# A change to a kernel

A Trainium2 kernel in Tile for eight cores. Each change is traced through the code before it is run; then its result is given, and at the end why.

## The inputs

From the reference program:

~~~python
kernel_name = 'mk_flamingo_gated_d1_seqx_r4_3bbf6c'
~~~

The reference program's inputs, by name, type and shape, before any split over the cores:

~~~text
x: bfloat16 [16, 256, 256]
ctx_1024: bfloat16 [16, 256, 256]
g_xattn: bfloat16 [1]
g_ffn: bfloat16 [1]
L0_xattn_Wq: bfloat16 [256, 256]
L0_xattn_bq: bfloat16 [256]
L0_xattn_Wk: bfloat16 [256, 256]
L0_xattn_bk: bfloat16 [256]
L0_xattn_Wv: bfloat16 [256, 256]
L0_xattn_bv: bfloat16 [256]
L0_xattn_Wo: bfloat16 [256, 256]
L0_xattn_bo: bfloat16 [256]
L0_ffn_w_router: bfloat16 [256, 8]
L0_ffn_w1: bfloat16 [8, 256, 512]
L0_ffn_w3: bfloat16 [8, 256, 512]
L0_ffn_w2: bfloat16 [8, 512, 256]
L0_ffn_ws1: bfloat16 [256, 512]
L0_ffn_ws3: bfloat16 [256, 512]
L0_ffn_ws2: bfloat16 [512, 256]
~~~

## The kernel

This version passes the check below.

~~~python
from concourse import mybir
import concourse.bass as bass
dt = mybir.dt
AF = mybir.ActivationFunctionType
ALU = mybir.AluOpType
AX = mybir.AxisListType
BF, F32 = dt.bfloat16, dt.float32
CAP = 96.0
UNSAFE_SQ = (4.0 * 60.0) ** 2
def input_shard_spec():
    ax = ("core_a", "core_b", "hbm")
    return {"x": (ax, None, None), "ctx_1024": (ax, None, None)}
def kernel(tc, ins, outs):
    nc = tc.nc
    x, ctx, out = ins["x"], ins["ctx_1024"], outs[0]
    w = {k[3:]: v for k, v in ins.items() if k.startswith("L0_")}
    with (
        tc.sbuf_pool(name="cst", bufs=1) as C,
        tc.sbuf_pool(name="wk", bufs=3) as W,
        tc.psum_pool(name="ps2", bufs=2) as P2,
        tc.psum_pool(name="ps3", bufs=3) as P3,
        tc.psum_pool(name="ps1", bufs=1) as P1,
    ):
        ones = C.tile([128, 128], BF, name="ones")
        nc.vector.memset(ones[:], 1.0)
        zrow = C.tile([128, 512], BF, name="zrow")
        nc.vector.memset(zrow[:], 0.0)
        ident = C.tile([128, 128], BF, name="ident")
        nc.gpsimd.affine_select(out=ident[:], in_=ones[:], compare_op=ALU.is_equal, fill=0.0, base=0,
                                pattern=[[-1, 128]], channel_multiplier=1)
        mhalf = C.tile([128, 2], F32, name="mhalf")
        nc.vector.memset(mhalf[:], -0.5)
        wn = {nm: C.tile([128, 2, 256], BF, name=nm + "_n") for nm in ("Wk", "Wq", "Wv", "Wo")}
        x_sb = C.tile([128, 2, 2, 256], BF, name="x_sb")
        c_sb = C.tile([128, 2, 2, 256], BF, name="c_sb")
        def ldw(eng, nm):
            eng.dma_start(out=wn[nm][:], in_=w["xattn_" + nm][:, :].rearrange("(t p) d -> p t d", p=128))
        def ldc(eng, b):
            eng.dma_start(out=c_sb[:, b], in_=ctx[b].rearrange("(t p) d -> p t d", p=128))
        def ldx(eng, g):
            eng.dma_start(out=x_sb[:, g], in_=x[:, g * 128:(g + 1) * 128, :].rearrange("b p d -> p b d"))
        bqr = C.tile([1, 256], BF, name="bqr")
        bvb = C.tile([128, 256], BF, name="bvb")
        bob = C.tile([128, 256], BF, name="bob")
        gx = C.tile([128, 2], BF, name="gx")
        wr = C.tile([128, 2, 8], BF, name="wr")
        ldx(nc.sync, 0)
        ldc(nc.scalar, 0)
        ldw(nc.sync, "Wk")
        ldw(nc.scalar, "Wq")
        warm = C.tile([128, 2], F32, name="warm")
        nc.scalar.activation(warm[:], mhalf[:], AF.Exp)
        nc.sync.dma_start(out=bqr[:], in_=w["xattn_bq"][None, :])
        ldw(nc.sync, "Wv")
        nc.sync.dma_start(out=bvb[:], in_=w["xattn_bv"][None, :].to_broadcast([128, 256]))
        ldc(nc.sync, 1)
        ldx(nc.sync, 1)
        nc.sync.dma_start(out=gx[:, 0:1], in_=ins["g_xattn"][None, :].to_broadcast([128, 1]))
        nc.sync.dma_start(out=gx[:, 1:2], in_=ins["g_ffn"][None, :].to_broadcast([128, 1]))
        ldw(nc.sync, "Wo")
        nc.sync.dma_start(out=bob[:], in_=w["xattn_bo"][None, :].to_broadcast([128, 256]))
        nc.sync.dma_start(out=wr[:], in_=w["ffn_w_router"][:, :].rearrange("(k p) e -> p k e", p=128))
        ws1 = C.tile([128, 2, 512], BF, name="ws1")
        ws3 = C.tile([128, 2, 512], BF, name="ws3")
        ws2 = C.tile([128, 4, 256], BF, name="ws2")
        nc.sync.dma_start(out=ws1[:], in_=w["ffn_ws1"][:, :].rearrange("(k p) h -> p k h", p=128))
        nc.sync.dma_start(out=ws3[:], in_=w["ffn_ws3"][:, :].rearrange("(k p) h -> p k h", p=128))
        nc.sync.dma_start(out=ws2[:], in_=w["ffn_ws2"][:, :].rearrange("(k p) d -> p k d", p=128))
        w1 = C.tile([128, 8, 2, 512], BF, name="w1")
        w3 = C.tile([128, 8, 2, 512], BF, name="w3")
        w2 = C.tile([128, 8, 4, 256], BF, name="w2")
        for e in range(8):
            nc.sync.dma_start(out=w1[:, e], in_=w["ffn_w1"][e].rearrange("(k p) h -> p k h", p=128))
            nc.sync.dma_start(out=w3[:, e], in_=w["ffn_w3"][e].rearrange("(k p) h -> p k h", p=128))
            nc.sync.dma_start(out=w2[:, e], in_=w["ffn_w2"][e].rearrange("(k p) d -> p k d", p=128))
        pm = P1.tile([128, 512], F32, name="pm", tag="o")
        def warm_pe(n, cols=512):
            for _ in range(n):
                nc.tensor.matmul(pm[:, 0:cols], ones[:], zrow[:, 0:cols], start=True, stop=True)
        warm_pe(6)
        V = C.tile([128, 2, 2, 16, 17], BF, name="V")
        nc.gpsimd.memset(V[:, :, :, :, 16:17], 1.0)
        hb = C.tile([128, 8], BF, name="hb")
        with nc.allow_low_precision("sums of zeros and a single one"):
            nc.vector.tensor_reduce(hb[:], ident[:].rearrange("p (j d) -> p j d", d=16), axis=AX.X, op=ALU.add)
        mcol = C.tile([128, 2], F32, name="mcol")
        nc.vector.tensor_reduce(mcol[:], hb[:].rearrange("p (i r) -> p r i", r=2), axis=AX.X, op=ALU.add)
        ltri = C.tile([128, 128], BF, name="ltri")
        nc.gpsimd.affine_select(out=ltri[:], in_=ones[:], compare_op=ALU.is_gt, fill=0.0, base=0,
                                pattern=[[1, 128]], channel_multiplier=-1)
        iota1 = C.tile([128, 128], BF, name="iota1")
        nc.gpsimd.iota(iota1[:], pattern=[[1, 128]], base=1, channel_multiplier=0, allow_small_or_imprecise_dtypes=True)
        bcol = C.tile([128, 2], F32, name="bcol")
        tg = C.tile([128, 2], F32, name="tg")
        def tr(dst, src):
            nc.tensor.transpose(dst, src, ident[:])
        def copy(eng, dst, src):
            if eng == "a":
                nc.scalar.copy(dst, src)
            else:
                nc.vector.tensor_copy(dst, src)
        def wT(nm, eng, scale=None, P=P3, tag="m"):
            t = C.tile([128, 2, 256], BF, name=nm + "_T")
            pt = P.tile([128, 2, 2, 128], BF, name="pt", tag=tag)
            for k in range(2):
                for r in range(2):
                    tr(pt[:, k, r, :], wn[nm][:, r, k * 128:(k + 1) * 128])
            if scale is not None:
                nc.vector.tensor_scalar(t[:], pt[:].rearrange("p k r f -> p k (r f)"), scale, None, ALU.mult)
            else:
                copy(eng, t[:], pt[:].rearrange("p k r f -> p k (r f)"))
            return t
        def transT(srcs, dst, eng):
            pt = P3.tile([128, 2, 2, 128], BF, name="pt", tag="m")
            for i, s in enumerate(srcs):
                for k in range(2):
                    tr(pt[:, k, i, :], s[:, k * 128:(k + 1) * 128])
            copy(eng, dst, pt[:].rearrange("p k r f -> p k (r f)"))
        def layernorm(src, dst, eng=None):
            n = src.shape[1]
            st = W.tile([128, n, 6], F32, name="st", tag="st")
            mv = W.tile([128, n, 2], F32, name="mv", tag="mv")
            for i in range(n):
                nc.vector.bn_stats(st[:, i, :], src[:, i, :])
                nc.vector.bn_aggr(mv[:, i, :], st[:, i, :])
            ve = W.tile([128, n], F32, name="ve", tag="ve")
            nc.vector.tensor_scalar(ve[:], mv[:, :, 1], 1e-5, None, ALU.add)
            rs = W.tile([128, n], F32, name="rs", tag="rs")
            nc.gpsimd.tensor_tensor(rs[:], ve[:], mhalf[:, 0:n], ALU.pow)
            for i in range(n):
                (eng or nc.vector).tensor_scalar(dst[:, i, :], src[:, i, :], mv[:, i, 0:1], rs[:, i:i + 1], ALU.subtract, ALU.mult)
        kT = C.tile([128, 2, 2, 256], BF, name="kT")
        qr = C.tile([128, 2, 2, 256], BF, name="qr")
        qT = C.tile([128, 2, 2, 2, 2, 128], BF, name="qT")
        xn = C.tile([128, 2, 2, 256], BF, name="xn")
        cT = C.tile([128, 2, 2, 256], BF, name="cT")
        xnT = C.tile([128, 2, 2, 256], BF, name="xnT")
        def kproj(b, h, eng):
            pp = P3.tile([128, 256], F32, name="pp", tag="m")
            for k in range(2):
                nc.tensor.matmul(pp[:], wkT[:, k, h * 128:(h + 1) * 128], cT[:, b, k, :], start=k == 0, stop=k == 1)
            copy(eng, kT[:, b, h], pp[:])
        def vproj(b):
            pp = P3.tile([128, 2, 256], F32, name="pp", tag="m")
            for t in range(2):
                for k in range(2):
                    nc.tensor.matmul(pp[:, t, :], cT[:, b, k, t * 128:(t + 1) * 128], wvT[:, k, :], start=k == 0, stop=k == 1)
            for t in range(2):
                nc.vector.tensor_tensor(V[:, b, t, :, 0:16], pp[:, t].rearrange("p (h d) -> p h d", d=16),
                                        bvb[:].rearrange("p (h d) -> p h d", d=16), ALU.add)
        def xtrans(g, bs, eng):
            n = len(bs)
            pt = P3.tile([128, 2, n * 128], BF, name="pt", tag="m")
            for i, b in enumerate(bs):
                for k in range(2):
                    tr(pt[:, k, i * 128:(i + 1) * 128], xn[:, g, b, k * 128:(k + 1) * 128])
            copy(eng, xnT[:, g, :, bs[0] * 128:(bs[0] + n) * 128], pt[:])
        def qproj(g, bs, h, eng):
            n = len(bs) * 128
            cols = slice(bs[0] * 128, bs[0] * 128 + n)
            pp = P3.tile([128, n], F32, name="pp", tag="m")
            for k in range(2):
                nc.tensor.matmul(pp[:], wqT[:, k, h * 128:(h + 1) * 128], xnT[:, g, k, cols], start=k == 0, stop=k == 1)
            if eng == "a":
                nc.scalar.activation(qr[:, g, h, cols], pp[:], AF.Identity, bias=bcol[:, h:h + 1])
            else:
                nc.vector.tensor_scalar(qr[:, g, h, cols], pp[:], bcol[:, h:h + 1], None, ALU.add)
            for par in range(2):
                nc.vector.tensor_scalar(qT[:, g, par, h].rearrange("p b t -> p (b t)")[:, cols], qr[:, g, h, cols],
                                        mcol[:, par:par + 1], None, ALU.mult)
        x2 = C.tile([128, 2, 2, 256], F32, name="x2")
        xb = C.tile([128, 2, 2, 256], F32, name="xb")
        xn2 = C.tile([128, 2, 2, 256], BF, name="xn2")
        xn2T = C.tile([128, 2, 2, 256], BF, name="xn2T")
        pos, pTs = {}, {}
        def S(j):
            g, b, h, ip = j // 8, (j // 4) % 2, (j // 2) % 2, 2 * (j % 2)
            ps = P2.tile([128, 2, 2, 2, 128], F32, name="ps", tag="s")
            for kc in range(2):
                for i in range(2):
                    r = 32 * (ip + i)
                    nc.tensor.matmul(ps[:, i, kc], kT[r:r + 32, b, h, kc * 128:(kc + 1) * 128],
                                     qT[r:r + 32, g, :, h, b, :], start=True, stop=True)
            pT = W.tile([128, 2, 2, 2, 128], BF, name="pT", tag="pT", bufs=4)
            nc.scalar.activation(pT[:], ps[:], AF.Exp, scale=0.25)
            pTs[j] = pT
        def PV(j):
            b, h, ip = (j // 4) % 2, (j // 2) % 2, 2 * (j % 2)
            if j % 4 == 0:
                pos[j // 4] = P1.tile([128, 16, 17], F32, name="po", tag="o")
            po, pT = pos[j // 4], pTs[j]
            for i in range(2):
                for par in range(2):
                    hd = h * 8 + 2 * (ip + i) + par
                    for kc in range(2):
                        nc.tensor.matmul(po[:, hd, :], pT[:, i, kc, par, :], V[:, b, kc, hd, :], start=kc == 0, stop=kc == 1)
        ons, oTs = {}, {}
        def norm(u):
            po = pos[u]
            rec = W.tile([128, 16], F32, name="rec", tag="rec")
            nc.vector.reciprocal(rec[:], po[:, :, 16])
            on = W.tile([128, 256], BF, name="on", tag="on")
            nc.vector.tensor_tensor(on[:].rearrange("p (h d) -> p h d", d=16), po[:, :, 0:16],
                                    rec[:].unsqueeze(2).to_broadcast([128, 16, 16]), ALU.mult)
            ons[u] = on
        def post1a(u):
            g, b = u // 2, u % 2
            on = ons[u]
            pt = P3.tile([128, 256], BF, name="pt", tag="m")
            for k in range(2):
                tr(pt[:, k * 128:(k + 1) * 128], on[:, k * 128:(k + 1) * 128])
            oT = W.tile([128, 256], BF, name="oT", tag="oT")
            nc.vector.tensor_copy(oT[:], pt[:])
            oTs[u] = oT
        def post1b(u):
            g, b = u // 2, u % 2
            oT = oTs[u]
            pw = P3.tile([128, 256], F32, name="pw", tag="m")
            for k in range(2):
                nc.tensor.matmul(pw[:], oT[:, k * 128:(k + 1) * 128], woT[:, k, :], start=k == 0, stop=k == 1)
            nc.vector.tensor_tensor(x2[:, g, b, :], pw[:], xb[:, g, b, :], ALU.add)
            layernorm(x2[:, g, b:b + 1, :], xn2[:, g, b:b + 1, :])
        lgs = [C.tile([128, 2, 8], F32, name=f"lg{g}") for g in range(2)]
        def post2(u):
            g, b = u // 2, u % 2
            pt2 = P3.tile([128, 2, 128], BF, name="pt2", tag="m")
            for k in range(2):
                tr(pt2[:, k, :], xn2[:, g, b, k * 128:(k + 1) * 128])
            nc.vector.tensor_copy(xn2T[:, g, :, b * 128:(b + 1) * 128], pt2[:])
            pl = P3.tile([128, 8], F32, name="pl", tag="m")
            for k in range(2):
                nc.tensor.matmul(pl[:], xn2T[:, g, k, b * 128:(b + 1) * 128], wr[:, k, :], start=k == 0, stop=k == 1)
            nc.vector.tensor_copy(lgs[g][:, b, :], pl[:])
        M = C.tile([128, 2, 2, 8], BF, name="M")
        cwb = C.tile([128, 2, 2, 8], BF, name="cwb")
        rks = [C.tile([128, 2, 8], F32, name=f"rk{g}") for g in range(2)]
        cw2 = C.tile([128, 2, 2, 8], F32, name="cw2")
        csort = C.tile([128, 2, 8], F32, name="csort")
        ctop = C.tile([128, 2, 8], F32, name="ctop")
        code = C.tile([1, 2], dt.int32, name="code")
        codes = [None, None]
        frac8 = C.tile([128, 8], F32, name="frac8")
        nc.gpsimd.iota(frac8[:], pattern=[[1, 8]], base=0, channel_multiplier=0, allow_small_or_imprecise_dtypes=True)
        unsafe = C.tile([1, 1], F32, name="unsafe")
        def bounds():
            sqk = C.tile([128, 2, 2, 256], BF, name="sqk")
            sqq = C.tile([128, 2, 2, 256], BF, name="sqq")
            for b in range(2):
                nc.gpsimd.tensor_tensor(sqk[:, b], kT[:, b], kT[:, b], ALU.mult)
            for g in range(2):
                nc.gpsimd.tensor_tensor(sqq[:, g], qr[:, g], qr[:, g], ALU.mult)
            pb = P3.tile([128, 2, 8, 8], F32, name="pb", tag="m")
            for i, sq in enumerate((sqk, sqq)):
                for j in range(8):
                    nc.tensor.matmul(pb[:, i, j, :], sq[:, j // 4, (j // 2) % 2, (j % 2) * 128:(j % 2 + 1) * 128], hb[:], start=True, stop=True)
            mk = W.tile([128, 2], BF, name="mk", tag="mk")
            nc.vector.tensor_reduce(mk[:], pb[:].rearrange("p i j h -> p i (j h)"), axis=AX.X, op=ALU.max)
            pk = P3.tile([1, 2, 128], F32, name="pk", tag="m")
            for i in range(2):
                nc.tensor.matmul(pk[:, i, :], mk[:, i:i + 1], ident[:], start=True, stop=True)
            kk = W.tile([1, 2], F32, name="kk", tag="kk")
            nc.vector.tensor_reduce(kk[:], pk[:], axis=AX.X, op=ALU.max)
            nc.vector.tensor_scalar(unsafe[:], kk[:, 0:1], kk[:, 1:2], UNSAFE_SQ, ALU.mult, ALU.is_gt)
            nc.vector.tensor_scalar(unsafe[:], unsafe[:], 4.0, None, ALU.mult)
        def flags(g):
            pn = P3.tile([128, 8], F32, name="pn", tag="m")
            for b in range(2):
                nc.tensor.matmul(pn[:], ones[:], M[:, g, b, :], start=b == 0, stop=b == 1)
            nc.vector.scalar_tensor_tensor(csort[:, g], frac8[:], 1.0 / 16.0, pn[:], ALU.mult, ALU.add)
            cf = W.tile([1, 9], F32, name="cf", tag="cf")
            nc.vector.tensor_scalar(cf[:, 0:8], csort[0:1, g], CAP + 0.75, None, ALU.is_gt)
            nc.vector.tensor_copy(cf[:, 8:9], unsafe[:])
            cs = W.tile([1, 1], F32, name="cs", tag="cs")
            nc.vector.tensor_reduce(cs[:], cf[:], axis=AX.X, op=ALU.add)
            nc.vector.tensor_copy(code[:, g:g + 1], cs[:])
            codes[g] = nc.values_load(code[0:1, g:g + 1], min_val=0, max_val=12)
        def overflow(g, i):
            nc.vector.max(ctop[:, g], csort[:, g])
            sel = W.tile([128, 8], F32, name="sel", tag="sel")
            nc.vector.tensor_scalar(sel[:], csort[:, g], ctop[:, g, i:i + 1], None, ALU.is_equal)
            tmp = W.tile([128, 2, 8], F32, name="tmp", tag="tmp")
            ei = W.tile([128, 1], F32, name="ei", tag="ei")
            nc.vector.tensor_tensor(tmp[:, 0], sel[:], frac8[:], ALU.mult)
            nc.vector.tensor_reduce(ei[:], tmp[:, 0], axis=AX.X, op=ALU.add)
            eint = W.tile([1, 1], dt.int32, name="eint", tag="eint")
            nc.vector.tensor_copy(eint[:], ei[0:1, :])
            e = nc.tensor.value_load(eint[0:1, 0:1], min_val=0, max_val=7)
            rki = W.tile([128, 2], F32, name="rki", tag="rki")
            cwi = W.tile([128, 2], BF, name="cwi", tag="cwi")
            for src, dst in ((rks[g][:], rki), (cwb[:, g], cwi)):
                nc.vector.tensor_tensor(tmp[:], src, sel[:].unsqueeze(1).to_broadcast([128, 2, 8]), ALU.mult)
                with nc.allow_low_precision("one nonzero term"):
                    nc.vector.tensor_reduce(dst[:], tmp[:], axis=AX.X, op=ALU.add)
            G = W.tile([128, 2, 128], BF, name="Go", tag="Go", bufs=1)
            for t in range(2):
                nc.vector.tensor_scalar(G[:, t], iota1[:], CAP, rki[:, t:t + 1], ALU.add, ALU.is_equal)
            px = P3.tile([128, 2, 128], F32, name="pxo", tag="m")
            for k in range(2):
                for t in range(2):
                    nc.tensor.matmul(px[:, k], xn2[:, g, t, k * 128:(k + 1) * 128], G[:, t], start=t == 0, stop=t == 1)
            xo = W.tile([128, 2, 128], BF, name="xo", tag="xo", bufs=1)
            nc.vector.tensor_copy(xo[:], px[:])
            pc = P3.tile([128, 1], F32, name="pco", tag="m")
            for t in range(2):
                nc.tensor.matmul(pc[:], G[:, t], cwi[:, t:t + 1], start=t == 0, stop=t == 1)
            cs = W.tile([128, 1], F32, name="cso", tag="cso")
            nc.vector.tensor_scalar(cs[:], pc[:], tg3[:, 2:3], None, ALU.mult)
            pg = P3.tile([128, 2, 128], BF, name="pgo", tag="m")
            for t in range(2):
                tr(pg[:, t], G[:, t])
            gt = W.tile([128, 2, 128], BF, name="gto", tag="gto", bufs=1)
            nc.vector.tensor_copy(gt[:], pg[:])
            p = P2.tile([128, 2, 4, 128], F32, name="p", tag="s")
            for wi, wt in enumerate((w1, w3)):
                wf = wt[:].rearrange("p e k h -> p (e k h)")
                for c in range(4):
                    for k in range(2):
                        nc.tensor.matmul(p[:, wi, c], wf[:, bass.ds(e * 1024 + (k * 512 + c * 128), 128)], xo[:, k],
                                         start=k == 0, stop=k == 1)
            h = W.tile([128, 4, 128], BF, name="h", tag="h")
            act_mul(h[:], p[:, 0], p[:, 1], [128, 4, 128], False, None)
            py = P3.tile([128, 256], F32, name="py", tag="m")
            wf = w2[:].rearrange("p e c d -> p (e c d)")
            for c in range(4):
                nc.tensor.matmul(py[:], h[:, c], wf[:, bass.ds(e * 1024 + c * 256, 256)], start=c == 0, stop=c == 3)
            ys = W.tile([128, 256], BF, name="ys", tag="ys")
            nc.vector.tensor_scalar(ys[:], py[:], cs[:], None, ALU.mult)
            for t in range(2):
                nc.tensor.matmul(accs[g][:, t, :], gt[:, t], ys[:], start=False, stop=True, skip_group_check=True)
        def redo(g):
            for b in range(2):
                po = P3.tile([128, 16, 17], F32, name="po", tag="m")
                for hd in range(16):
                    h, i, par = hd // 8, (hd % 8) // 2, hd % 2
                    ps = P2.tile([128, 256], F32, name="psq", tag="s")
                    nc.tensor.matmul(ps[:], qT[32 * i:32 * i + 32, g, par, h, b, :], kT[32 * i:32 * i + 32, b, h, :], start=True, stop=True)
                    mx = W.tile([128, 1], F32, name="mx", tag="mx")
                    nc.vector.tensor_reduce(mx[:], ps[:], axis=AX.X, op=ALU.max)
                    nc.vector.tensor_scalar(mx[:], mx[:], -0.25, None, ALU.mult)
                    pe = W.tile([128, 256], BF, name="pe", tag="on")
                    nc.scalar.activation(pe[:], ps[:], AF.Exp, bias=mx[:], scale=0.25)
                    pt = P3.tile([128, 2, 128], BF, name="pt", tag="m")
                    for k in range(2):
                        tr(pt[:, k], pe[:, k * 128:(k + 1) * 128])
                    pT = W.tile([128, 2, 128], BF, name="pTr", tag="oT")
                    nc.vector.tensor_copy(pT[:], pt[:])
                    for k in range(2):
                        nc.tensor.matmul(po[:, hd, :], pT[:, k], V[:, b, k, hd, :], start=k == 0, stop=k == 1)
                u = 2 * g + b
                pos[u] = po
                norm(u)
                post1a(u)
                post1b(u)
                post2(u)
            route(g)
            nc.vector.tensor_scalar(cw2[:, g], cwb[:, g], tg3[:, 2:3], None, ALU.mult)
            for cp in range(2):
                SG1(g, cp, False)
            SG2(g, accs[g])
            for e in range(8):
                hs = W.tile([128, 4, 256], BF, name="hs", tag="hs")
                for cp in range(2):
                    p = P2.tile([128, 2, 2, 256], F32, name="p", tag="s")
                    for wi, wt in enumerate((w1, w3)):
                        for ci in range(2):
                            c = cp * 2 + ci
                            for k in range(2):
                                nc.tensor.matmul(p[:, wi, ci, :], wt[:, e, k, c * 128:(c + 1) * 128], xn2T[:, g, k, :],
                                                 start=k == 0, stop=k == 1)
                    act_mul(hs[:, cp * 2:cp * 2 + 2, :], p[:, 0], p[:, 1], [128, 2, 256], False, None)
                for t in range(2):
                    py = P3.tile([128, 256], F32, name="py", tag="m")
                    for c in range(4):
                        nc.tensor.matmul(py[:], hs[:, c, t * 128:(t + 1) * 128], w2[:, e, c, :], start=c == 0, stop=c == 3)
                    nc.vector.scalar_tensor_tensor(x2[:, g, t, :], py[:], cw2[:, g, t, e:e + 1], x2[:, g, t, :], ALU.mult, ALU.add)
        def route(g):
            lg = lgs[g]
            m8 = W.tile([128, 2, 8], F32, name="m8", tag="m8")
            for b in range(2):
                nc.vector.max(m8[:, b, :], lg[:, b, :])
            nc.vector.tensor_tensor(M[:, g], lg[:], m8[:, :, 1:2].to_broadcast([128, 2, 8]), ALU.is_ge)
            pr = P3.tile([128, 2, 8], F32, name="pr", tag="m")
            nc.tensor.matmul(pr[:, 0, :], ltri[:], M[:, g, 0, :], start=True, stop=True)
            nc.tensor.matmul(pr[:, 1, :], ltri[:], M[:, g, 1, :], start=True, stop=False)
            nc.tensor.matmul(pr[:, 1, :], ones[:], M[:, g, 0, :], start=False, stop=True)
            df = W.tile([128, 2, 8], F32, name="df", tag="df")
            nc.vector.tensor_tensor(df[:], lg[:], m8[:, :, 0:1].to_broadcast([128, 2, 8]), ALU.subtract)
            ex = W.tile([128, 2, 8], F32, name="ex", tag="ex")
            nc.scalar.activation(ex[:], df[:], AF.Exp)
            rk = rks[g]
            nc.vector.scalar_tensor_tensor(rk[:], pr[:], 1.0, M[:, g], ALU.add, ALU.mult)
            sm = W.tile([128, 2], F32, name="sm", tag="sm")
            nc.vector.tensor_reduce(sm[:], ex[:], axis=AX.X, op=ALU.add)
            rc = W.tile([128, 2], F32, name="rc", tag="rc")
            nc.vector.reciprocal(rc[:], sm[:])
            nc.vector.tensor_tensor(ex[:], ex[:], M[:, g], ALU.mult)
            nc.vector.tensor_tensor(cwb[:, g], ex[:], rc[:].unsqueeze(2).to_broadcast([128, 2, 8]), ALU.mult)
        def act_mul(h_out, p1, p3, shape, tanh_form, scal):
            sl = W.tile(shape, BF, name="sl", tag="sl")
            if tanh_form:
                nc.scalar.activation(sl[:], p1, AF.Tanh, scale=0.5)
                u = W.tile(shape, BF, name="u", tag="u")
                nc.vector.scalar_tensor_tensor(u[:], sl[:], 1.0, p1, ALU.add, ALU.mult)
                sl = u
            else:
                nc.scalar.activation(sl[:], p1, AF.Silu)
            if scal is None:
                nc.vector.tensor_tensor(h_out, p3, sl[:], ALU.mult)
            else:
                nc.vector.scalar_tensor_tensor(h_out, p3, scal, sl[:], ALU.mult, ALU.mult)
        accs, hss = {}, {}
        def SG1(g, cp, tanh_form):
            if cp == 0:
                hss[g] = W.tile([128, 4, 256], BF, name="hs", tag="hs")
            hs = hss[g]
            p = P2.tile([128, 2, 2, 256], F32, name="p", tag="s")
            for wi, wt in enumerate((ws1, ws3)):
                for ci in range(2):
                    c = cp * 2 + ci
                    for k in range(2):
                        nc.tensor.matmul(p[:, wi, ci, :], wt[:, k, c * 128:(c + 1) * 128], xn2T[:, g, k, :],
                                         start=k == 0, stop=k == 1)
            act_mul(hs[:, cp * 2:cp * 2 + 2, :], p[:, 0], p[:, 1], [128, 2, 256], tanh_form, tg3[:, 1:2] if tanh_form else tg3[:, 0:1])
        def SG2(g, acc=None):
            if acc is None:
                acc = (P1 if g else P3).tile([128, 2, 256], F32, name="acc", tag="mo"[g])
                accs[g] = acc
            nc.tensor.matmul(acc[:].rearrange("p a b -> p (a b)"), zrow[0:1, 0:128], zrow[0:1, :], start=True, stop=False, skip_group_check=True)
            hs = hss[g]
            for t in range(2):
                for c in range(4):
                    nc.tensor.matmul(acc[:, t, :], hs[:, c, t * 128:(t + 1) * 128], ws2[:, c, :], start=False, stop=False,
                                     skip_group_check=True)
        Gs = [C.tile([128, 2, 8, 128], BF, name=f"G{g}") for g in range(2)]
        GTs = [C.tile([128, 8, 2, 128], BF, name=f"GT{g}") for g in range(2)]
        xgs = [C.tile([128, 2, 2, 512], BF, name=f"xg{g}") for g in range(2)]
        csls = [C.tile([128, 8], F32, name=f"csl{g}") for g in range(2)]
        def Gbuild(g, hf):
            for e in range(4 * hf, 4 * hf + 4):
                for t in range(2):
                    nc.vector.tensor_scalar(Gs[g][:, t, e, :], iotc[:], rks[g][:, t, e:e + 1], None, ALU.is_equal)
        def gather(g, hf):
            px = P2.tile([128, 2, 512], F32, name="px", tag="s")
            for k in range(2):
                for t in range(2):
                    nc.tensor.matmul(px[:, k, :], xn2[:, g, t, k * 128:(k + 1) * 128],
                                     Gs[g][:, t, 4 * hf:4 * hf + 4, :].rearrange("p e r -> p (e r)"), start=t == 0, stop=t == 1)
                copy("av"[k], xgs[g][:, hf, k], px[:, k])
        def gslot(g, ntanh):
            pc = P3.tile([128, 8], F32, name="pc", tag="m")
            for e in range(8):
                for t in range(2):
                    nc.tensor.matmul(pc[:, e:e + 1], Gs[g][:, t, e, :], cwb[:, g, t, e:e + 1], start=t == 0, stop=t == 1)
            if ntanh:
                nc.vector.tensor_scalar(csls[g][:, 0:ntanh], pc[:, 0:ntanh], tg3[:, 0:1], None, ALU.mult)
            nc.vector.tensor_scalar(csls[g][:, ntanh:8], pc[:, ntanh:8], tg3[:, 2:3], None, ALU.mult)
        def gtrans(g, hf, eng):
            pg = P3.tile([128, 4, 2, 128], BF, name="pg", tag="m")
            for e in range(4):
                for t in range(2):
                    tr(pg[:, e, t, :], Gs[g][:, t, 4 * hf + e, :])
            copy(eng, GTs[g][:, 4 * hf:4 * hf + 4], pg[:])
        hts, yss = {}, {}
        def G1(g, e, tanh_form):
            p = P2.tile([128, 2, 4, 128], F32, name="p", tag="s")
            for wi, wt in enumerate((w1[:, e], w3[:, e])):
                for c in range(4):
                    for k in range(2):
                        nc.tensor.matmul(p[:, wi, c, :], wt[:, k, c * 128:(c + 1) * 128],
                                         xgs[g][:, e // 4, k, (e % 4) * 128:(e % 4 + 1) * 128], start=k == 0, stop=k == 1)
            h = W.tile([128, 4, 128], BF, name="h", tag="h")
            act_mul(h[:], p[:, 0], p[:, 1], [128, 4, 128], tanh_form, None)
            hts[g, e] = h
        def G2(g, e):
            h = hts[g, e]
            py = P3.tile([128, 256], F32, name="py", tag="m")
            for c in range(4):
                nc.tensor.matmul(py[:], h[:, c, :], w2[:, e, c, :], start=c == 0, stop=c == 3)
            ys = W.tile([128, 256], BF, name="ys", tag="ys")
            nc.scalar.mul(ys[:], py[:], csls[g][:, e:e + 1])
            yss[g, e] = ys
        def SC(g, e):
            for t in range(2):
                nc.tensor.matmul(accs[g][:, t, :], GTs[g][:, e, t, :], yss[g, e][:], start=False, stop=e == 7 and t == 1, skip_group_check=True)
        mine = C.tile([128, 2, 2, 256], BF, name="mine")
        every = [C.tile([128, 8, 512], BF, name=f"every{g}") for g in range(2)]
        def finish(g):
            def total():
                nc.vector.tensor_tensor(mine[:, g], accs[g][:], x2[:, g], ALU.add)
            total()
            with tc.If(codes[g] > 0):
                with tc.If(codes[g] > 3) as c:
                    redo(g)
                with c.Else():
                    overflow(g, 0)
                    with tc.If(codes[g] > 1):
                        overflow(g, 1)
                        with tc.If(codes[g] > 2):
                            overflow(g, 2)
                total()
            with tc.collective(replica_groups=[list(range(8))], shared_outs=[every[g][:]], sems=1) as cc:
                (recv,) = cc.sems
                cc.remote_dma_broadcast_einops(every[g][:], mine[:, g].rearrange("p t d -> p (t d)"),
                                               remote_sem=recv, repeat="R p f -> S p R f")
                cc.wait_inc(recv, 16, acquire=[every[g][:]])
            for b in range(2):
                nc.sync.dma_start(out=out[:, g * 128:(g + 1) * 128, :].rearrange("(r b) p d -> b p r d", b=2)[b],
                                  in_=every[g][:].rearrange("p r (b d) -> b p r d", b=2)[b])
        iotc = C.tile([128, 128], BF, name="iotc")
        nc.vector.tensor_scalar(iotc[:], iota1[:], 96.5, None, ALU.is_lt)
        nc.vector.tensor_tensor(iotc[:], iotc[:], iota1[:], ALU.mult)
        nc.vector.tensor_scalar(iotc[:], iotc[:], 0.25, None, ALU.max)
        transT([c_sb[:, 0, t, :] for t in range(2)], cT[:, 0], "a")
        layernorm(x_sb[:, 0, 0:1], xn[:, 0, 0:1])
        wkT = wT("Wk", "v")
        wqT = wT("Wq", "a", P=P2, tag="s")
        xtrans(0, (0,), "v")
        warm_pe(1, 128)
        for h in range(2):
            nc.tensor.matmul(pm[:, h:h + 1], bqr[:, h * 128:(h + 1) * 128], ones[0:1, 0:1], start=True, stop=True)
        nc.vector.tensor_copy(bcol[:], pm[:, 0:2])
        kproj(0, 0, "a")
        wvT = wT("Wv", "v", P=P2, tag="s")
        qproj(0, (0,), 0, "v")
        S(0)
        kproj(0, 1, "a")
        qproj(0, (0,), 1, "v")
        S(1)
        transT([c_sb[:, 1, t, :] for t in range(2)], cT[:, 1], "v")
        layernorm(x_sb[:, 0, 1:2], xn[:, 0, 1:2])
        vproj(0)
        S(2)
        xtrans(0, (1,), "v")
        PV(0)
        kproj(1, 0, "v")
        S(3)
        qproj(0, (1,), 0, "v")
        PV(1)
        kproj(1, 1, "v")
        qproj(0, (1,), 1, "v")
        S(4)
        PV(2)
        vproj(1)
        S(5)
        PV(3)
        norm(0)
        nc.scalar.activation(tg[:], gx[:], AF.Tanh)
        tg3 = C.tile([128, 3], F32, name="tg3")
        for i, s in enumerate((1.0 / 3.0, 1.0 / 6.0, 2.0 / 3.0)):
            nc.gpsimd.tensor_scalar(tg3[:, i:i + 1], tg[:, 1:2], s, None, ALU.mult)
        tbo = C.tile([128, 256], F32, name="tbo")
        nc.gpsimd.tensor_scalar(tbo[:], bob[:], tg[:, 0:1], None, ALU.mult)
        nc.gpsimd.tensor_tensor(xb[:, 0, 0, :], tbo[:], x_sb[:, 0, 0, :], ALU.add)
        woT = wT("Wo", "v", scale=tg[:, 0:1])
        S(6)
        PV(4)
        post1a(0)
        layernorm(x_sb[:, 1], xn[:, 1], nc.gpsimd)
        S(7)
        PV(5)
        post1b(0)
        for g, b in ((0, 1), (1, 0), (1, 1)):
            nc.gpsimd.tensor_tensor(xb[:, g, b, :], tbo[:], x_sb[:, g, b, :], ALU.add)
        xtrans(1, (0, 1), "v")
        PV(6)
        qproj(1, (0, 1), 0, "v")
        qproj(1, (0, 1), 1, "v")
        bounds()
        S(8)
        PV(7)
        norm(1)
        post2(0)
        S(9)
        PV(8)
        post1a(1)
        S(10)
        PV(9)
        post1b(1)
        S(11)
        PV(10)
        post2(1)
        S(12)
        PV(11)
        norm(2)
        route(0)
        SG1(0, 0, True)
        S(13)
        PV(12)
        post1a(2)
        Gbuild(0, 0)
        S(14)
        PV(13)
        post1b(2)
        SG1(0, 1, True)
        Gbuild(0, 1)
        flags(0)
        S(15)
        PV(14)
        post2(2)
        gather(0, 0)
        PV(15)
        norm(3)
        gather(0, 1)
        SG2(0)
        post1a(3)
        NT = 2
        G1(0, 0, True)
        post1b(3)
        gslot(0, NT)
        gtrans(0, 0, "a")
        G1(0, 1, True)
        G2(0, 0)
        post2(3)
        route(1)
        gtrans(0, 1, "a")
        G1(0, 2, NT > 2)
        G2(0, 1)
        SC(0, 0)
        Gbuild(1, 0)
        flags(1)
        for e in range(2, 8):
            if e < 7:
                G1(0, e + 1, False)
            else:
                SG1(1, 0, False)
            if e == 3:
                Gbuild(1, 1)
            G2(0, e)
            SC(0, e - 1)
            if e == 4:
                gather(1, 0)
            if e == 5:
                gather(1, 1)
            if e == 6:
                gslot(1, 0)
        SG1(1, 1, False)
        SC(0, 7)
        finish(0)
        gtrans(1, 0, "v")
        SG2(1)
        gtrans(1, 1, "v")
        G1(1, 0, False)
        for e in range(8):
            if e < 7:
                G1(1, e + 1, False)
            G2(1, e)
            if e > 0:
                SC(1, e - 1)
        SC(1, 7)
        finish(1)
~~~

## The check

Each version is built for the chip and then run in the instruction-level simulator with its race detector on. The run must end, and the outputs must be finite and agree with the reference within bounds. A version can fail by a data race, a semaphore race, a deadlock, NaN or inf, wrong values, a read of memory that it has not written, or a refusal by the build. The simulator fills memory that was never written with NaN and refuses most reads of bytes that still belong to an earlier tile. Tile gives a tile its slot at its first write; tiles of one tag take their slots in the order in which the code first writes them, while other ready work may be reordered; a deadlock over slots is found when the kernel is built. The race detector takes semaphore waits and drains, with what follows from them, as order. Queue order serves between TensorE's matmuls and transposes, except in the row-tile case below; on another engine it does not order a compute instruction's write after an earlier compute instruction's read, whatever the distance. It also counts as data races, when nothing orders them, two engines on one PSUM bank and 32-partition quadrant, reads included; two matmuls from different row tiles of one tiling mode into one bank and quadrant; and two Pool instructions in which different Q7 cores both read or both write the same 16 partitions, the cores being counted from each operand's start partition. A wait on an engine's compute instruction covers its earlier compute instructions. Most reads of SBUF or PSUM bytes last written under another tensor's name are refused, padding included.

## Change 1, to the kernel above

~~~diff
--- before.py
+++ after.py
@@ -60,15 +60,13 @@
         ldw(nc.sync, "Wo")
         nc.sync.dma_start(out=bob[:], in_=w["xattn_bo"][None, :].to_broadcast([128, 256]))
         nc.sync.dma_start(out=wr[:], in_=w["ffn_w_router"][:, :].rearrange("(k p) e -> p k e", p=128))
-        ws1 = C.tile([128, 2, 512], BF, name="ws1")
-        ws3 = C.tile([128, 2, 512], BF, name="ws3")
-        ws2 = C.tile([128, 4, 256], BF, name="ws2")
-        nc.sync.dma_start(out=ws1[:], in_=w["ffn_ws1"][:, :].rearrange("(k p) h -> p k h", p=128))
-        nc.sync.dma_start(out=ws3[:], in_=w["ffn_ws3"][:, :].rearrange("(k p) h -> p k h", p=128))
-        nc.sync.dma_start(out=ws2[:], in_=w["ffn_ws2"][:, :].rearrange("(k p) d -> p k d", p=128))
-        w1 = C.tile([128, 8, 2, 512], BF, name="w1")
-        w3 = C.tile([128, 8, 2, 512], BF, name="w3")
-        w2 = C.tile([128, 8, 4, 256], BF, name="w2")
+        w1 = C.tile([128, 9, 2, 512], BF, name="w1")
+        w3 = C.tile([128, 9, 2, 512], BF, name="w3")
+        w2 = C.tile([128, 9, 4, 256], BF, name="w2")
+        ws1, ws3, ws2 = w1[:, 8], w3[:, 8], w2[:, 8]
+        nc.sync.dma_start(out=ws1, in_=w["ffn_ws1"][:, :].rearrange("(k p) h -> p k h", p=128))
+        nc.sync.dma_start(out=ws3, in_=w["ffn_ws3"][:, :].rearrange("(k p) h -> p k h", p=128))
+        nc.sync.dma_start(out=ws2, in_=w["ffn_ws2"][:, :].rearrange("(k p) d -> p k d", p=128))
         for e in range(8):
             nc.sync.dma_start(out=w1[:, e], in_=w["ffn_w1"][e].rearrange("(k p) h -> p k h", p=128))
             nc.sync.dma_start(out=w3[:, e], in_=w["ffn_w3"][e].rearrange("(k p) h -> p k h", p=128))
@@ -234,9 +232,10 @@
         M = C.tile([128, 2, 2, 8], BF, name="M")
         cwb = C.tile([128, 2, 2, 8], BF, name="cwb")
         rks = [C.tile([128, 2, 8], F32, name=f"rk{g}") for g in range(2)]
-        cw2 = C.tile([128, 2, 2, 8], F32, name="cw2")
+        cw2 = C.tile([128, 2, 9], F32, name="cw2")
+        onr = C.tile([128, 2, 256], BF, name="onr")
         csort = C.tile([128, 2, 8], F32, name="csort")
-        ctop = C.tile([128, 2, 8], F32, name="ctop")
+        ctop = C.tile([128, 2, 16], F32, name="ctop")
         code = C.tile([1, 2], dt.int32, name="code")
         codes = [None, None]
         frac8 = C.tile([128, 8], F32, name="frac8")
@@ -275,9 +274,8 @@
             nc.vector.tensor_copy(code[:, g:g + 1], cs[:])
             codes[g] = nc.values_load(code[0:1, g:g + 1], min_val=0, max_val=12)
         def overflow(g, i):
-            nc.vector.max(ctop[:, g], csort[:, g])
             sel = W.tile([128, 8], F32, name="sel", tag="sel")
-            nc.vector.tensor_scalar(sel[:], csort[:, g], ctop[:, g, i:i + 1], None, ALU.is_equal)
+            nc.vector.tensor_scalar(sel[:], csort[:, g], ctop[:, g, bass.ds(i, 1)], None, ALU.is_equal)
             tmp = W.tile([128, 2, 8], F32, name="tmp", tag="tmp")
             ei = W.tile([128, 1], F32, name="ei", tag="ei")
             nc.vector.tensor_tensor(tmp[:, 0], sel[:], frac8[:], ALU.mult)
@@ -328,51 +326,67 @@
             for t in range(2):
                 nc.tensor.matmul(accs[g][:, t, :], gt[:, t], ys[:], start=False, stop=True, skip_group_check=True)
         def redo(g):
+            kf, qf = kT[:].rearrange("p b h t -> p (b h t)"), qT[:, g].rearrange("p r h b t -> p (r h b t)")
+            vf, of = V[:].rearrange("p b k h d -> p (b k h d)"), onr[:].rearrange("p b d -> p (b d)")
             for b in range(2):
-                po = P3.tile([128, 16, 17], F32, name="po", tag="m")
-                for hd in range(16):
-                    h, i, par = hd // 8, (hd % 8) // 2, hd % 2
-                    ps = P2.tile([128, 256], F32, name="psq", tag="s")
-                    nc.tensor.matmul(ps[:], qT[32 * i:32 * i + 32, g, par, h, b, :], kT[32 * i:32 * i + 32, b, h, :], start=True, stop=True)
-                    mx = W.tile([128, 1], F32, name="mx", tag="mx")
-                    nc.vector.tensor_reduce(mx[:], ps[:], axis=AX.X, op=ALU.max)
-                    nc.vector.tensor_scalar(mx[:], mx[:], -0.25, None, ALU.mult)
-                    pe = W.tile([128, 256], BF, name="pe", tag="on")
-                    nc.scalar.activation(pe[:], ps[:], AF.Exp, bias=mx[:], scale=0.25)
-                    pt = P3.tile([128, 2, 128], BF, name="pt", tag="m")
+                with tc.For_i(0, 2) as h:
+                    po = P3.tile([128, 8, 17], F32, name="pr", tag="m")
+                    kh = W.tile([128, 256], BF, name="kh", tag="kh", bufs=1)
+                    qh = W.tile([128, 2, 128], BF, name="qh", tag="qh", bufs=1)
+                    vh = W.tile([128, 2, 8, 17], BF, name="vh", tag="vh", bufs=1)
+                    nc.vector.tensor_copy(kh[:], kf[:, bass.ds(h * 256 + b * 512, 256)])
+                    for par in range(2):
+                        nc.vector.tensor_copy(qh[:, par], qf[:, bass.ds(h * 256 + (par * 512 + b * 128), 128)])
                     for k in range(2):
-                        tr(pt[:, k], pe[:, k * 128:(k + 1) * 128])
-                    pT = W.tile([128, 2, 128], BF, name="pTr", tag="oT")
-                    nc.vector.tensor_copy(pT[:], pt[:])
-                    for k in range(2):
-                        nc.tensor.matmul(po[:, hd, :], pT[:, k], V[:, b, k, hd, :], start=k == 0, stop=k == 1)
+                        nc.vector.tensor_copy(vh[:, k].rearrange("p j d -> p (j d)"), vf[:, bass.ds(h * 136 + (b * 2 + k) * 272, 136)])
+                    for j in range(8):
+                        r, par = 32 * (j // 2), j % 2
+                        ps = P2.tile([128, 256], F32, name="psq", tag="s")
+                        nc.tensor.matmul(ps[:], qh[r:r + 32, par], kh[r:r + 32], start=True, stop=True)
+                        mx = W.tile([128, 1], F32, name="mx", tag="mx")
+                        nc.vector.tensor_reduce(mx[:], ps[:], axis=AX.X, op=ALU.max)
+                        nc.vector.tensor_scalar(mx[:], mx[:], -0.25, None, ALU.mult)
+                        pe = W.tile([128, 256], BF, name="pe", tag="on")
+                        nc.scalar.activation(pe[:], ps[:], AF.Exp, bias=mx[:], scale=0.25)
+                        pt = P3.tile([128, 2, 128], BF, name="pt", tag="m")
+                        for k in range(2):
+                            tr(pt[:, k], pe[:, k * 128:(k + 1) * 128])
+                        pT = W.tile([128, 2, 128], BF, name="pTr", tag="oT")
+                        nc.vector.tensor_copy(pT[:], pt[:])
+                        for k in range(2):
+                            nc.tensor.matmul(po[:, j, :], pT[:, k], vh[:, k, j], start=k == 0, stop=k == 1)
+                    rec = W.tile([128, 8], F32, name="rec", tag="rec")
+                    nc.vector.reciprocal(rec[:], po[:, :, 16])
+                    nc.vector.tensor_tensor(of[:, bass.ds(h * 128 + b * 256, 128)].rearrange("p (h d) -> p h d", d=16), po[:, :, 0:16],
+                                            rec[:].unsqueeze(2).to_broadcast([128, 8, 16]), ALU.mult)
+            for b in range(2):
                 u = 2 * g + b
-                pos[u] = po
-                norm(u)
+                ons[u] = onr[:, b]
                 post1a(u)
                 post1b(u)
                 post2(u)
             route(g)
-            nc.vector.tensor_scalar(cw2[:, g], cwb[:, g], tg3[:, 2:3], None, ALU.mult)
-            for cp in range(2):
-                SG1(g, cp, False)
-            SG2(g, accs[g])
-            for e in range(8):
+            nc.vector.tensor_scalar(cw2[:, :, 0:8], cwb[:, g], tg3[:, 2:3], None, ALU.mult)
+            nc.vector.tensor_copy(cw2[:, :, 8:9], tg3[:, 0:1].unsqueeze(1).to_broadcast([128, 2, 1]))
+            w1f, w3f = (wt[:].rearrange("p e k h -> p (e k h)") for wt in (w1, w3))
+            w2f, cwf = w2[:].rearrange("p e c d -> p (e c d)"), cw2[:].rearrange("p t e -> p (t e)")
+            with tc.For_i(0, 9) as e:
                 hs = W.tile([128, 4, 256], BF, name="hs", tag="hs")
                 for cp in range(2):
                     p = P2.tile([128, 2, 2, 256], F32, name="p", tag="s")
-                    for wi, wt in enumerate((w1, w3)):
+                    for wi, wf in enumerate((w1f, w3f)):
                         for ci in range(2):
                             c = cp * 2 + ci
                             for k in range(2):
-                                nc.tensor.matmul(p[:, wi, ci, :], wt[:, e, k, c * 128:(c + 1) * 128], xn2T[:, g, k, :],
+                                nc.tensor.matmul(p[:, wi, ci, :], wf[:, bass.ds(e * 1024 + (k * 512 + c * 128), 128)], xn2T[:, g, k, :],
                                                  start=k == 0, stop=k == 1)
                     act_mul(hs[:, cp * 2:cp * 2 + 2, :], p[:, 0], p[:, 1], [128, 2, 256], False, None)
                 for t in range(2):
                     py = P3.tile([128, 256], F32, name="py", tag="m")
                     for c in range(4):
-                        nc.tensor.matmul(py[:], hs[:, c, t * 128:(t + 1) * 128], w2[:, e, c, :], start=c == 0, stop=c == 3)
-                    nc.vector.scalar_tensor_tensor(x2[:, g, t, :], py[:], cw2[:, g, t, e:e + 1], x2[:, g, t, :], ALU.mult, ALU.add)
+                        nc.tensor.matmul(py[:], hs[:, c, t * 128:(t + 1) * 128], w2f[:, bass.ds(e * 1024 + c * 256, 256)], start=c == 0, stop=c == 3)
+                    nc.vector.scalar_tensor_tensor(x2[:, g, t, :], py[:], cwf[:, bass.ds(e + t * 9, 1)], x2[:, g, t, :], ALU.mult, ALU.add)
+            nc.vector.tensor_copy(mine[:, g], x2[:, g])
         def route(g):
             lg = lgs[g]
             m8 = W.tile([128, 2, 8], F32, name="m8", tag="m8")
@@ -492,12 +506,10 @@
                 with tc.If(codes[g] > 3) as c:
                     redo(g)
                 with c.Else():
-                    overflow(g, 0)
-                    with tc.If(codes[g] > 1):
-                        overflow(g, 1)
-                        with tc.If(codes[g] > 2):
-                            overflow(g, 2)
-                total()
+                    nc.vector.max(ctop[:, g, 0:8], csort[:, g])
+                    with tc.For_i(0, codes[g]) as i:
+                        overflow(g, i)
+                    total()
             with tc.collective(replica_groups=[list(range(8))], shared_outs=[every[g][:]], sems=1) as cc:
                 (recv,) = cc.sems
                 cc.remote_dma_broadcast_einops(every[g][:], mine[:, g].rearrange("p t d -> p (t d)"),
~~~

### Trace

1. The hunks, in order.
   - Hunk 1: `ws1`, `ws3`, `ws2` become views `w1[:, 8]`, `w3[:, 8]`, `w2[:, 8]` of weight tiles with nine entries.
   - Hunk 2: `cw2` becomes [128,2,9] and loses its group axis, `onr` [128,2,256] is new, and `ctop` widens to 16 columns.
   - Hunk 3: `overflow` loses its `max` and reads `ctop[:, g, bass.ds(i, 1)]`.
   - Hunk 4: `redo` gets a `For_i` over half-heads with copies `kh`, `qh`, `vh` (one buffer each) and `po` [128,8,17] in tag "m". It also gets a `For_i(0, 9)` over experts, with the shared expert as entry 8, and a final copy to `mine`.
   - Hunk 5: `finish` computes `max` once, loops `For_i(0, codes[g])`, and calls the second `total()` only in the Else branch.

2. Weight views. `w1[:, 8]` is [128,2,512] and `w2[:, 8]` is [128,4,256], the old shapes. `SG1` indexes `wt[:, k, c * 128:(c + 1) * 128]`, with no use of the old tile type. The DMA writes `out=ws1` under the name `w1`, and reads go through the same tile. Entries 0 to 7 are filled by the expert loop, so all nine are written. The three weight tiles hold 9*2048 = 18432 bytes each, what the separate tiles held together. New space is about 1 KiB for `onr` and 1.5 KiB for `kh`, `qh`, `vh`, so growth is small.

3. `cw2`. Is the shared weight right?
   - Before, `SG1(g, cp, False)` multiplied by `tg3[:, 0:1]`, which is tanh(g)/3, inside the hidden product, and `SG2` added it with weight one.
   - Now `act_mul(..., False, None)` leaves the hidden product plain, and `cwf[:, bass.ds(e + t * 9, 1)]` at e = 8 takes column 8 or 17. `tensor_copy(cw2[:, :, 8:9], ...)` fills those with tanh(g)/3. The scale is linear after the hidden product, so only rounding changes.
   - Experts use columns 0 to 7 and 9 to 16, written from `cwb[:, g]` times 2*tanh(g)/3. The last index is 17 of 18.
   - One `cw2` serves both groups; Tile tracks the write of `redo(1)` against the reads of `redo(0)`.

4. Flat offsets in `redo`.
   - `kT` is [b,h,256]: b*512 + h*256, last end 512+256+256 = 1024, the row length.
   - `qT[:, g]` is [par,h,b,128]: par*512 + h*256 + b*128, last end 512+256+128+128 = 1024.
   - `V` is [b,k,16,17]: one (b,k) block is 272 and half the heads are 136, last end 3*272+136+136 = 1088, the row length.
   - `onr`: b*256 + h*128, last end 512.
   - Old head hd = 8h + 2i + par; new j = 2i + par, with `r, par = 32 * (j // 2), j % 2`. At j = 0 this is row 0, parity 0; at j = 5 row 64, parity 1; at j = 7 row 96, parity 1. All match.

5. Operand rules in the half-head loop. `qh[r:r + 32, par]` and `kh[r:r + 32]` start at the same partition, 0, 32, 64 or 96, as row tiles need. Their outputs `psq` are separate tag "s" tiles. A slot of that tag spans two banks, since the largest tile is 4096 bytes, so consecutive row tiles never share a bank while live, and reuse waits for the readers of `ps`. The copies `kh`, `qh`, `vh` are SBUF to SBUF on VectorE with starts on element boundaries. The normalising multiply has one PSUM input, `po`, and `rec` from SBUF, which fits the VectorE limit of one PSUM tensor input that the Trainium skill's PSUM page gives.

6. Accumulation in `po`. Each head's 17 columns get `start=k == 0` and then `stop`. `po[:, j]` starts only after head j-1 has stopped. The PSUM page says a starting matmul clears bits of the bank and not data, so finished heads keep their values. No two groups are open at once there.

7. Slots of tag "m", three buffers. At `finish(0)`, `accs[0]` sits in one until the Else branch ends. In the half-head loop the first writes go pt(0), po, pt(1), and so on. pt(0) takes one free slot, po the other, and pt(1) waits for the copy of pt(0) into `pT`, which needs no further slot. Can po starve? It is first written after pt(0)'s copy and before pt(1), so it has a slot. It is freed after the multiply into `of`. The later `pt`, `pw`, `pt2`, `pl`, `pr`, `py` are short-lived. At g = 1 the accumulator is in P1 tag "o", so there is more room. Removing `SG2(g, accs[g])` takes no wait that another read needs.

8. Loop-carried data. `kh`, `qh`, `vh` have one buffer, rewritten at h = 1 while h = 0 matmuls read them. `For_i` ends each trip with a drain and an all-engine barrier, so those reads are finished. `x2` is added in place over e = 0, 1, ..., 8, on VectorE, with the same barrier between trips; within a trip t = 0 and t = 1 are disjoint. `onr` is written in four pieces, (b,h) = (0,0), (0,1), (1,0), (1,1), before `post1a` reads `onr[:, b]`. It is fully written then, under its own name. The slices `on[:, k * 128:...]` work on a [128,256] view.

9. Expert loop bounds. At e = 8, k = 1, c = 3: 8192+512+384+128 = 9216 = 9*1024. For `w2f`, 8192+768+256 = 9216. Both end at the row. In `overflow` e is at most 7, within the longer row. `SG1` and `SG2` outside `redo` still use `hss`, and `redo` makes its own `hs`.

10. `overflow` loop. Else is entered for codes 1 to 3, so i runs 0; 0,1; or 0,1,2. `max` fills `ctop[:, g, 0:8]` before the loop. Declared `max_val=12` allows i up to 11, and width 16 holds column 11, so a range check fits; the columns 8 to 15 that nobody writes are never reached. `csort` is not altered between trips, so one `max` suffices. `iota1`, `rks`, `cwb`, `xn2` and `Go` are rebuilt or unchanged. The scatter uses `start=False` onto `accs[g]`, whose bits `SG2` set, so three trips add. The barrier orders `value_load` of `eint` and its buffer between trips.

11. Result path. In `redo`, `mine[:, g]` is copied from `x2`, which now holds residual, shared part and experts; before, `total()` added the shared accumulator. In Else `total()` recomputes from `accs` plus unchanged `x2`. Both branches write `mine` before the broadcast reads it. A core taking no branch keeps the first `total()`. The collective is outside the `If`, so every core issues it.

12. Register operands. Is a pointer scalar with a register offset on VectorE acceptable, as in `ctop[:, g, bass.ds(i, 1)]` and `cwf[:, bass.ds(...)]`? The passing code used `bass.ds` only on TensorE operands. The Trainium skill does not say for pointer scalars; it mentions register-held starts for VectorE tensors. `tc.For_i(0, 2)` also leaves out the step shown in the usual form, and whether it has a default is not printed. Neither is contradicted by a printed line, so both stay as build risk. The 9-trip and 2-trip loops have constant ends; `codes[g]` is already a value every engine compares in `tc.If`.

13. Weighing. Offsets, bounds, slots, scales and branch paths close on code lines. The riskiest new access is the loop-indexed scalar `cwf[:, bass.ds(e + t * 9, 1)]`, closed for bounds by `cw2` [128,2,9] and for contents by the two writes just before the loop. What remains is a refusal by the build over a register scalar or the loop call. The forecast is a pass.

Verdict before the run: it passes the check (chance of passing: 78 in 100).

### Result

The version deadlocked.

~~~text
concourse.bass_interp.DeadlockException: Deadlock detected!
Tile pt_1335 (needed by I-1307, BassTileLoopBlock from kernel.py::332) is waiting for a slot of tag 'm' of pool 'ps3' (bufs=3); only 1 of that tag's slots is held (by acc_869), but this control-flow block can't start until as many are free as its body uses.
If the tiles on a line above must be live at the same time, raise bufs= for their tag or give some of them another tag.
Core 0 deadlocked waiting for tile slot pt_1335 (space=PSUM, bytes=262144, tag=Some("m_ps3_104")) in instruction I-1307
Core 0, ins I-1443, BassTileLoopBlock from kernel.py::332 deadlocked waiting for instruction I-1432, InstActivation from kernel.py::350 to start in instruction I-1443
Core 0, ins I-1443, BassTileLoopBlock from kernel.py::332 deadlocked waiting for instruction I-1311, BassTileBranchHintPlaceholder from kernel.py::332 to start in instruction I-1443
Core 0, ins I-1443, BassTileLoopBlock from kernel.py::332 deadlocked waiting for instruction I-1429, InstTensorReduce from kernel.py::347 to start in instruction I-1443
Core 0, ins I-1443, BassTileLoopBlock from kernel.py::332 deadlocked waiting for instruction I-1308, BassTileBranchHintPlaceholder from kernel.py::332 to start in instruction I-1443
Core 0, ins I-1443, BassTileLoopBlock from kernel.py::332 deadlocked waiting for instruction I-1437, InstTensorCopy from kernel.py::355 to start in instruction I-1443
Core 0, ins I-1443, BassTileLoopBlock from kernel.py::332 deadlocked waiting for instruction I-1434, InstMatmult from kernel.py::94 to start in instruction I-1443
Core 0, ins I-1443, BassTileLoopBlock from kernel.py::332 deadlocked waiting for instruction I-1324, InstTensorCopy from kernel.py::339 to start in instruction I-1443
Core 0, ins I-1443, BassTileLoopBlock from kernel.py::332 deadlocked waiting for instruction I-1326, InstTensorCopy from concourse/ker
~~~

## Trying a fix

The first line names `pt_1335`, needed by loop block I-1307; the bracket names `acc_869` as the one held slot of three of tag 'm'. Line 332 is `with tc.For_i(0, 2) as h:`. Counting back 14 numbers per head from the activation I-1432 makes `pt_1335` the `pt` of j = 0. The body writes `po` and eight `pt` in 'm', so it likely claims all three slots; `acc` leaves two. Step 7 counted live tiles, but the change's loop must have its slots before it starts, and `acc` lives on for Else. The message is cut; this loop shows. Moving only `po` leaves eight `pt`, so `pt` goes to 's', free there. Overflow's new loop has four tiles of 'm' beside `acc`: `pxo` and `pgo` move too. The expert loop has two.

~~~diff
--- before.py
+++ after.py
@@ -293,5 +293,5 @@
             for t in range(2):
                 nc.vector.tensor_scalar(G[:, t], iota1[:], CAP, rki[:, t:t + 1], ALU.add, ALU.is_equal)
-            px = P3.tile([128, 2, 128], F32, name="pxo", tag="m")
+            px = P2.tile([128, 2, 128], F32, name="pxo", tag="s")
             for k in range(2):
                 for t in range(2):
@@ -304,5 +304,5 @@
             cs = W.tile([128, 1], F32, name="cso", tag="cso")
             nc.vector.tensor_scalar(cs[:], pc[:], tg3[:, 2:3], None, ALU.mult)
-            pg = P3.tile([128, 2, 128], BF, name="pgo", tag="m")
+            pg = P2.tile([128, 2, 128], BF, name="pgo", tag="s")
             for t in range(2):
                 tr(pg[:, t], G[:, t])
@@ -349,5 +349,5 @@
                         pe = W.tile([128, 256], BF, name="pe", tag="on")
                         nc.scalar.activation(pe[:], ps[:], AF.Exp, bias=mx[:], scale=0.25)
-                        pt = P3.tile([128, 2, 128], BF, name="pt", tag="m")
+                        pt = P2.tile([128, 2, 128], BF, name="pt", tag="s")
                         for k in range(2):
                             tr(pt[:, k], pe[:, k * 128:(k + 1) * 128])
~~~

The half-head body now has one tile of 'm' and the overflow body two, which fit beside `acc`. Both use the two slots of 's', which nothing outside holds there; `ps` is read before `pt` is first written, and `pxo` is read before `p` is first written. All three fit the 4096-byte slot, so PSUM does not grow. What the deadlock may have hidden is a fault of register-offset operands or runtime loop bounds, which weighs most. Chance of passing: 77 in 100.

The patched version passed the check.

The run confirms that the build finds its slots and accepts the register-offset operands and the runtime bound; no printed line shows which arms of `finish` the inputs took, and it was not run on a chip. The patch cures the fault and keeps every loop of the change. Its price is shared slots: `ps` and `pt` now rotate through the same two slots of 's', and in `overflow` `pxo` and `pgo` share them with `p`. The need for the `overflow` hunks is unproven.

## Why change 1 failed

The rule comes from the message: a control-flow block "can't start until as many are free as its body uses". Before the change, `redo` put `po` and `pt` on tag "m" beside the accumulator too, but as unrolled code with no `For_i` around them, inside `tc.If` blocks only, and it passed. The message shows one slot of three held, by `acc_869`, so two were free and the loop's body must count as more than two. How Tile counts the demand of either kind of block is not printed.

On a chip. The build stops while the instructions are being ordered, so no program exists and nothing reaches a chip.

The trace in hindsight. Step 7 went wrong. It knew that `accs[0]` holds a slot, then played the loop as straight-line code: "pt(0) takes one free slot, po the other, and pt(1) waits for the copy". That assumes that a tile inside the body may wait for an earlier one with the loop already running. Listing the body's tiles of the tag against the two free slots would have shown the danger, given the block rule.

Step 13's claim that slots close on code lines falls with it. Step 12 looked for a build refusal in `tc.For_i(0, 2)` and the `bass.ds` scalars; the patched version keeps both and passes, so the build refuses neither. Step 7 was right that group 1's accumulator sits in `P1`, which leaves group 0 as the case that fails.

To carry over. When unrolled code is moved into a `For_i`, compare the slots of each tag that the body uses with the slots left by tiles held across the loop; rotation that works in unrolled code may not satisfy the block's start condition. More tiles than slots is a reason to look, not a fault in itself: the patched half-head body writes sixteen tiles of tag "s" and builds with that tag's two slots, which nothing outside the loop holds.
